# Prologue of the pipelined attention and cross-attention phase: hand-ordered first tiles across the engines, with new PSUM bank choices for the early score and projection tiles

A Trainium2 kernel in raw Bass, reviewed for correctness before it was run.

## The reference

~~~python
import numpy as np
import jax
import jax.numpy as jnp
def _softmax(x, axis=-1):
    return jax.nn.softmax(x, axis=axis)
def _gelu(x):
    return jax.nn.gelu(x, approximate=True)
def _silu(x):
    return jax.nn.silu(x)
def _sigmoid(x):
    return jax.nn.sigmoid(x)
def _layernorm(x, axis=-1, eps=1e-05):
    m = jnp.mean(x, axis=axis, keepdims=True)
    v = jnp.var(x, axis=axis, keepdims=True)
    return (x - m) / jnp.sqrt(v + eps)
def _scatter_add(tgt, idx, src, axis=0):
    return tgt.at[idx].add(src)
def _segment_sum(src, seg, n):
    return jax.ops.segment_sum(src, seg, n)
kernel_name = 'mk_decoder_preln_d1_seqx_r4_77c778'
def setup_inputs(seed: int=0):
    np.random.seed(seed)
    _w = jnp.asarray
    def _rec_inputs():
        import jax
        import jax.numpy as jnp
        _rk = jax.random.key(seed)
        x = 7.22e-05 + 1 * jax.random.normal(jax.random.fold_in(_rk, 1), (2, 1024, 256), jnp.float32)
        _lenS = 1024 - jax.random.randint(jax.random.fold_in(_rk, 7), (2,), 0, max(1, 1024 // 4) + 1, jnp.int32)
        _lenS2 = 154 - jax.random.randint(jax.random.fold_in(_rk, 8), (2,), 0, max(1, 154 // 4) + 1, jnp.int32)
        _ctx_1024P = jax.random.normal(jax.random.fold_in(_rk, 11), (2, 16, 256), jnp.float32)
        _ctx_1024c = jax.random.dirichlet(jax.random.fold_in(_rk, 511), 0.3 * jnp.ones((16,), jnp.float32), (2, 154))
        _ctx_1024t = jnp.einsum('bsk,bkd->bsd', _ctx_1024c, _ctx_1024P)
        _ctx_1024t = _ctx_1024t * jax.lax.rsqrt(jnp.mean(jnp.square(_ctx_1024t)) + 1e-12) * 0.953939
        ctx_1024 = 4.13588e-05 + 0.999923 * (_ctx_1024t + 0.3 * jax.random.normal(jax.random.fold_in(_rk, 611), (2, 154, 256), jnp.float32))
        return (x, ctx_1024)
    x, ctx_1024 = _rec_inputs()
    def _L0_attn_setup():
        import jax, jax.numpy as jnp
        import numpy as np
        D_MODEL = 256
        key = jax.random.key(seed)
        ks = jax.random.split(key, 7)
        scale = 1.0 / np.sqrt(D_MODEL)
        x = jax.random.normal(ks[0], (4, 1024, D_MODEL), dtype=jnp.float32)
        Wq = jax.random.uniform(ks[1], (D_MODEL, D_MODEL), jnp.float32, -scale, scale)
        bq = jax.random.uniform(ks[2], (D_MODEL,), jnp.float32, -scale, scale)
        Wk = jax.random.uniform(ks[3], (D_MODEL, D_MODEL), jnp.float32, -scale, scale)
        bk = jax.random.uniform(ks[4], (D_MODEL,), jnp.float32, -scale, scale)
        Wv = jax.random.uniform(ks[5], (D_MODEL, D_MODEL), jnp.float32, -scale, scale)
        bv = jax.random.uniform(ks[6], (D_MODEL,), jnp.float32, -scale, scale)
        return {'x': x, 'Wq': Wq, 'bq': bq, 'Wk': Wk, 'bk': bk, 'Wv': Wv, 'bv': bv}
    _L0_attn_all = _L0_attn_setup()
    _L0_attn_in = {k: v for k, v in _L0_attn_all.items() if k in ('Wq', 'bq', 'Wk', 'bk', 'Wv', 'bv')}
    del _L0_attn_all
    def _L0_xattn_setup():
        import jax, jax.numpy as jnp
        import numpy as np
        DIM = 256
        CTX_DIM = 256
        HEADS = 8
        DIM_HEAD = 64
        INNER = HEADS * DIM_HEAD
        EPS = 1e-05
        def _layer_norm(x, gamma, beta):
            mu = jnp.mean(x, axis=-1, keepdims=True)
            var = jnp.mean(jnp.square(x - mu), axis=-1, keepdims=True)
            return (x - mu) * jax.lax.rsqrt(var + EPS) * gamma + beta
        key = jax.random.key(seed)
        ks = jax.random.split(key, 8)
        b, n, m = (4, 512, 512)
        x = jax.random.normal(ks[0], (b, n, DIM), dtype=jnp.float32)
        context = jax.random.normal(ks[1], (b, m, CTX_DIM), dtype=jnp.float32)
        Wq = jax.random.normal(ks[2], (DIM, INNER), dtype=jnp.float32) / np.sqrt(DIM)
        Wkv = jax.random.normal(ks[3], (CTX_DIM, 2 * INNER), dtype=jnp.float32) / np.sqrt(CTX_DIM)
        Wout = jax.random.normal(ks[4], (INNER, DIM), dtype=jnp.float32) / np.sqrt(INNER)
        bout = jnp.zeros((DIM,), dtype=jnp.float32)
        g1 = jnp.ones((DIM,), dtype=jnp.float32)
        b1 = jnp.zeros((DIM,), dtype=jnp.float32)
        g2 = jnp.ones((CTX_DIM,), dtype=jnp.float32)
        b2 = jnp.zeros((CTX_DIM,), dtype=jnp.float32)
        return {'x': x, 'context': context, 'g1': g1, 'b1': b1, 'g2': g2, 'b2': b2, 'Wq': Wq, 'Wkv': Wkv, 'Wout': Wout, 'bout': bout}
    _L0_xattn_all = _L0_xattn_setup()
    _L0_xattn_in = {k: v for k, v in _L0_xattn_all.items() if k in ('g1', 'b1', 'g2', 'b2', 'Wq', 'Wkv', 'Wout', 'bout')}
    del _L0_xattn_all
    def _L0_ffn_setup():
        import jax, jax.numpy as jnp
        import numpy as np
        key = jax.random.key(seed)
        ks = jax.random.split(key, 5)
        B, T, D, E = (4, 512, 256, 8)
        inputs = jax.random.normal(ks[0], (B, T, D), dtype=jnp.float32)
        Wr = jax.random.normal(ks[1], (D, E), dtype=jnp.float32) * 0.02
        br = jnp.zeros((E,), dtype=jnp.float32)
        W1 = jax.random.normal(ks[2], (E, D, D), dtype=jnp.float32) * 0.02
        b1 = jnp.zeros((E, D), dtype=jnp.float32)
        W2 = jax.random.normal(ks[3], (E, D, D), dtype=jnp.float32) * 0.02
        b2 = jnp.zeros((E, D), dtype=jnp.float32)
        return {'inputs': inputs, 'Wr': Wr, 'br': br, 'W1': W1, 'b1': b1, 'W2': W2, 'b2': b2}
    _L0_ffn_all = _L0_ffn_setup()
    _L0_ffn_in = {k: v for k, v in _L0_ffn_all.items() if k in ('Wr', 'br', 'W1', 'b1', 'W2', 'b2')}
    del _L0_ffn_all
    return {'x': x, 'ctx_1024': ctx_1024, 'L0_attn_Wq': _L0_attn_in['Wq'], 'L0_attn_bq': _L0_attn_in['bq'], 'L0_attn_Wk': _L0_attn_in['Wk'], 'L0_attn_bk': _L0_attn_in['bk'], 'L0_attn_Wv': _L0_attn_in['Wv'], 'L0_attn_bv': _L0_attn_in['bv'], 'L0_xattn_g1': _L0_xattn_in['g1'], 'L0_xattn_b1': _L0_xattn_in['b1'], 'L0_xattn_g2': _L0_xattn_in['g2'], 'L0_xattn_b2': _L0_xattn_in['b2'], 'L0_xattn_Wq': _L0_xattn_in['Wq'], 'L0_xattn_Wkv': _L0_xattn_in['Wkv'], 'L0_xattn_Wout': _L0_xattn_in['Wout'], 'L0_xattn_bout': _L0_xattn_in['bout'], 'L0_ffn_Wr': _L0_ffn_in['Wr'], 'L0_ffn_br': _L0_ffn_in['br'], 'L0_ffn_W1': _L0_ffn_in['W1'], 'L0_ffn_b1': _L0_ffn_in['b1'], 'L0_ffn_W2': _L0_ffn_in['W2'], 'L0_ffn_b2': _L0_ffn_in['b2']}
def reference(x, ctx_1024, L0_attn_Wq, L0_attn_bq, L0_attn_Wk, L0_attn_bk, L0_attn_Wv, L0_attn_bv, L0_xattn_g1, L0_xattn_b1, L0_xattn_g2, L0_xattn_b2, L0_xattn_Wq, L0_xattn_Wkv, L0_xattn_Wout, L0_xattn_bout, L0_ffn_Wr, L0_ffn_br, L0_ffn_W1, L0_ffn_b1, L0_ffn_W2, L0_ffn_b2):
    import jax
    import jax.numpy as jnp
    def _L0_attn_ref(x, Wq, bq, Wk, bk, Wv, bv):
        import jax, jax.numpy as jnp
        import numpy as np
        D_MODEL = 256
        Q = jnp.einsum('bsd,de->bse', x, Wq) + bq
        K = jnp.einsum('bsd,de->bse', x, Wk) + bk
        V = jnp.einsum('bsd,de->bse', x, Wv) + bv
        scale = 1.0 / jnp.sqrt(jnp.asarray(x.shape[-1], x.dtype))
        scores = jnp.einsum('bqd,bkd->bqk', Q, K) * scale
        weights = jax.nn.softmax(scores, axis=-1)
        return jnp.einsum('bqk,bkd->bqd', weights, V)
    def _L0_xattn_ref(x, context, g1, b1, g2, b2, Wq, Wkv, Wout, bout):
        import jax, jax.numpy as jnp
        import numpy as np
        DIM = 256
        CTX_DIM = 256
        HEADS = 8
        DIM_HEAD = 64
        INNER = HEADS * DIM_HEAD
        EPS = 1e-05
        def _layer_norm(x, gamma, beta):
            mu = jnp.mean(x, axis=-1, keepdims=True)
            var = jnp.mean(jnp.square(x - mu), axis=-1, keepdims=True)
            return (x - mu) * jax.lax.rsqrt(var + EPS) * gamma + beta
        b, n, _ = x.shape
        m = context.shape[1]
        scale = DIM_HEAD ** (-0.5)
        xn = _layer_norm(x, g1, b1)
        cn = _layer_norm(context, g2, b2)
        q = xn @ Wq
        kv = cn @ Wkv
        k, v = jnp.split(kv, 2, axis=-1)
        q = q.reshape(b, n, HEADS, DIM_HEAD).transpose(0, 2, 1, 3)
        k = k.reshape(b, m, HEADS, DIM_HEAD).transpose(0, 2, 1, 3)
        v = v.reshape(b, m, HEADS, DIM_HEAD).transpose(0, 2, 1, 3)
        sim = jnp.einsum('bhid,bhjd->bhij', q, k) * scale
        attn = jax.nn.softmax(sim, axis=-1)
        out = jnp.einsum('bhij,bhjd->bhid', attn, v)
        out = out.transpose(0, 2, 1, 3).reshape(b, n, INNER)
        return out @ Wout + bout
    def _L0_ffn_ref(inputs, Wr, br, W1, b1, W2, b2):
        import jax, jax.numpy as jnp
        import numpy as np
        B, T, D = inputs.shape
        E = Wr.shape[1]
        x = inputs.reshape(B * T, D)
        N = x.shape[0]
        C = N // E
        logits = x @ Wr + br
        probs = jax.nn.softmax(logits, axis=-1)
        gate = jnp.max(probs, axis=-1, keepdims=True)
        idx = jnp.argmax(probs, axis=-1)
        mask = jax.nn.one_hot(idx, E, dtype=jnp.float32)
        pos = (jnp.cumsum(mask, axis=0) * mask).astype(jnp.int32)
        mask = mask * (pos < C).astype(jnp.float32)
        mask_flat = jnp.sum(mask, axis=-1, keepdims=True)
        gate = gate * mask_flat
        combine = (gate * mask_flat * jax.nn.one_hot(idx, E, dtype=jnp.float32))[..., None] * jax.nn.one_hot(pos, C, dtype=jnp.float32)
        dispatch = combine
        expert_in = jnp.einsum('nd,nec->ecd', x, dispatch)
        h = jax.nn.relu(jnp.einsum('ecd,edf->ecf', expert_in, W1) + b1[:, None, :])
        eo = jnp.einsum('ecf,efd->ecd', h, W2) + b2[:, None, :]
        out = jnp.einsum('ecd,nec->nd', eo, combine)
        return out.reshape(B, T, D)
    x = x + _L0_attn_ref(_layernorm(x, axis=-1), L0_attn_Wq, L0_attn_bq, L0_attn_Wk, L0_attn_bk, L0_attn_Wv, L0_attn_bv)
    x = x + _L0_xattn_ref(_layernorm(x, axis=-1), ctx_1024, L0_xattn_g1, L0_xattn_b1, L0_xattn_g2, L0_xattn_b2, L0_xattn_Wq, L0_xattn_Wkv, L0_xattn_Wout, L0_xattn_bout)
    x = x + _L0_ffn_ref(_layernorm(x, axis=-1), L0_ffn_Wr, L0_ffn_br, L0_ffn_W1, L0_ffn_b1, L0_ffn_W2, L0_ffn_b2)
    return x
_drawn_inputs = setup_inputs
def setup_inputs(seed=0):
    import zlib
    import numpy as np
    out = dict(_drawn_inputs(seed))
    spreads = {'L0_xattn_g1': (1.0, 0.2),
     'L0_xattn_b1': (0.0, 0.61),
     'L0_xattn_g2': (1.0, 0.2),
     'L0_xattn_b2': (0.0, 0.1),
     'L0_xattn_bout': (0.0, 0.1),
     'L0_ffn_br': (0.0, 0.562),
     'L0_ffn_b1': (0.0, 0.8),
     'L0_ffn_b2': (0.0, 0.531)}
    factors = {'L0_attn_Wq': 4.794,
     'L0_attn_bq': 8.0,
     'L0_attn_Wk': 4.695,
     'L0_attn_bk': 8.0,
     'L0_attn_Wv': 2.847,
     'L0_ffn_Wr': 4.062,
     'L0_ffn_W1': 8.0,
     'L0_ffn_W2': 8.0}
    for name, (base, spread) in spreads.items():
        noise = np.random.default_rng([zlib.crc32(name.encode()), seed]).standard_normal(out[name].shape)
        drawn = base * np.exp(spread * noise) if base else spread * noise
        out[name] = jnp.asarray(drawn.astype(out[name].dtype))
    for name, factor in factors.items():
        out[name] = (out[name] * factor).astype(out[name].dtype)
    return out
~~~

## The kernel before

This version passed the check below.

Parts that the change does not touch are left out, as marked.

~~~python
from contextlib import ExitStack
import concourse.bass as bass
from concourse import mybir
ALU = mybir.AluOpType
ACT = mybir.ActivationFunctionType
AX = mybir.AxisListType.X
F32 = mybir.dt.float32
F32R = mybir.dt.float32r
BF16 = mybir.dt.bfloat16
I32 = mybir.dt.int32
P = 128
B, S, D = 2, 1024, 256
M = 154
CT = 77
H, DH = 8, 64
E = 8
KB = D // P
TB = S // P
T = B * TB
N = B * S
CAP = N // E
REM = M - P
HG = 4
RK = HG * REM
NBLK = H + H // HG
HM = H * M
REC = D + 4
EPS = 1e-5
FAR = 4096.0
SIMG = [(0, 3), (3, 6), (6, 8)]
SLAB = 212800
OUT_SPLIT = 6
def at(off, n):
    return slice(off, off + n) if isinstance(off, int) else bass.ds(off, n)
def batch_of(t):
    return t // TB if isinstance(t, int) else (t >> 3).with_bounds(min_val=0, max_val=B - 1)
def known_zero(t):
    return isinstance(t, int) and t == 0
def build(nc, x, ctx_in, Wq, bq, Wk, bk, Wv, bv, g1, b1, g2, b2, WqX, Wkv, Wout, bout, Wr, br, W1, fb1, W2, fb2, out):
    X = x.rearrange("b (t p) d -> p (b t) d", p=P)
    OUT = out.rearrange("b s d -> (b s) d")
    slots = nc.dram_tensor("slots", [N, REC], F32)
# ... lines 43 to 45 left out
    with ExitStack() as whole:
        def sem(ctx, name):
            return ctx.enter_context(nc.semaphore(name))
        slab = whole.enter_context(nc.sbuf_tensor("slab", [P, SLAB], mybir.dt.uint8))
# ... lines 50 to 61 left out
        ps = whole.enter_context(nc.psum_tensor("ps", [P, 8, 512], F32))
# ... lines 63 to 68 left out
        KW_AT = end = (end + 31) // 32 * 32
        (KWh, KWl), end = lay(end, [(f"KW{s}", [P, B * KB * HM], F32R) for s in "hl"])
        VW_AT = end
        (VWh, VWl), end = lay(end, [(f"VW{s}", [P, B * NBLK * D], F32R) for s in "hl"])
        XR_AT = end
        (xr,), end = lay(end, [("xr", [P, T * D], F32)])
        XT_AT = end
        (xhTh, xhTl), end = lay(end, [(f"xhT{s}", [P, B * KB * S], F32R) for s in "hl"])
        V_AT = end
        (Vh, Vl), end = lay(end, [(f"V{s}", [P, T * D], F32R) for s in "hl"])
        V_END = end
        (GTh, GTl), TEMP = lay(end, [("GTh", [P, KB, 2 * P], F32R), ("GTl", [P, KB, 2 * P], F32R)])
        xr3 = xr[:].rearrange("p (t c) -> p t c", c=D)
        ROW = 4 * D
        slots_set = sem(whole, "slots_set")
        b1_ld = sem(whole, "b1_ld")
        b2_ld = sem(whole, "b2_ld")
        def keep_warm(n, bank):
            for _ in range(n):
                nc.tensor.matmul(ps[:, bank, 0:P], ones[:], ones[:], start=True, stop=True)
        def project_xh(bank, tokens_at):
            for k in range(KB):
                for d in range(KB):
# ... lines 92 to 95 left out
            return last
        def high_g(bank, k):
            return nc.scalar.activation(GTh[:, k, :], ps[:, bank, k * 2 * P:(k + 1) * 2 * P], ACT.Identity, bias=cb[:, k:k + 1], scale=1.0)
        def low_g(bank, k):
            return nc.vector.scalar_tensor_tensor(out=GTl[:, k, :], in0=ps[:, bank, k * 2 * P:(k + 1) * 2 * P], scalar=cb[:, k:k + 1],
                                                  in1=GTh[:, k, :].bitcast(F32), op0=ALU.add, op1=ALU.subtract)
# ... lines 102 to 124 left out
        with ExitStack() as ph:
# ... lines 126 to 129 left out
            Q = {n: sem(ph, "a_" + n) for n in names}
# ... lines 131 to 148 left out
            WARM = {("am", 0): 14, ("kv", 0): 18}
            VWG = [(0, 2), (1, 3), (4, 6), (5, 7)]
# ... lines 151 to 203 left out
            def _(pool):
# ... lines 205 to 242 left out
                for t in range(T):
# ... lines 244 to 253 left out
                    if t == 5:
                        split_lo(3)
                        g.memset(init[:], 0.0).then_inc(Q["init_done"], 1)
                        pool.wait_ge(Q["init_done"], 1)
                        g.iota(init[:, REC - 1:REC].bitcast(I32), pattern=[[0, 1]], base=int(FAR), channel_multiplier=0).then_inc(Q["init_done"], 1)
                        g.iota(tokens[:], pattern=[[P, T]], base=0, channel_multiplier=1).then_inc(Q["iota_done"], 1)
                    if t in (7, 10, 13):
# ... lines 261 to 475 left out
        PSC = D ** -0.5
        P2SC = DH ** -0.5
        with ExitStack() as ph:
# ... lines 479 to 518 left out
            Q = {n: sem(ph, n) for n in names}
            holes = [KW_AT, KW_AT + 4 * B * KB * HM, VW_AT, VW_AT + 4 * B * NBLK * D,
                     XT_AT, XT_AT + 4 * B * KB * S, V_AT, V_AT + 4 * T * D]
            W = {}
# ... lines 523 to 531 left out
            SPLIT = {T - 1: (5, 0), T: (2, 0), T + 1: (3, 2), T + 2: (2, 2)}
# ... lines 533 to 538 left out
            (P2z, P2rz), _ = lay(XT_AT + 4 * KB * S, [("P2_last", [P, HM], F32), ("P2r_last", [P, H, REM], F32)])
            (P2Thz,), _ = lay(XT_AT + 4 * (B + 1) * KB * S, [("P2Th_last", [P, NBLK * P], F32R)])
            (P2Tlz,), _ = lay(V_AT + TB * ROW, [("P2Tl_last", [P, NBLK * P], F32R)])
            (rec_last, idx_last), _ = lay(holes[1] + 4 * (E // 2) * KB * D, [("rec_last", [P, REC], F32), ("idx_last", [P, 1], I32)])
            (rec_last1, idx_last1, b1rows), end = lay(holes[0] + 4 * (E // 2) * KB * D, [
# ... lines 544 to 546 left out
            def rec_of(t):
                return {T - 2: rec_last1, T - 1: rec_last}.get(t, rec) if isinstance(t, int) else rec
            def idx_of(t):
                return {T - 2: idx_last1, T - 1: idx_last}.get(t, idx) if isinstance(t, int) else idx
            def p2_of(t):
                return (P2z, P2rz) if isinstance(t, int) and t == T - 1 else (P2, P2r)
            def p2t_of(t):
                return (P2Thz, P2Tlz) if isinstance(t, int) and t == T - 1 else (P2Th, P2Tl)
            def piece(i, part):
                e, n = order[i]
                return W[n, part, e // (E // 2)][:, e % (E // 2), :]
            block = ph.enter_context(nc.Block())
            BIG = ps[:].rearrange("p b n -> p (b n)")
            def bank(i):
                return ps[:, i, :]
            def out_bank(t):
                return bank(6 if isinstance(t, int) and t == T - 1 else 3)
            def z3_bank(t):
                return bank(5 if isinstance(t, int) and t == T - 1 else 4)
            def score_bank(t):
                return {1: 6, 2: 3}.get(t, 1) if isinstance(t, int) else 1
            def r3_of(t):
                return r3s[t - (T - 4) if isinstance(t, int) and t > T - 4 else 0]
            LOOP = (5, T - 1)
            def slots_of(eng, slot, first):
                for s in range(first, LOOP[0]):
                    slot(s, s % 2)
                with eng.Fori(*LOOP, 2) as s:
                    slot(s, 1)
                    slot(s + 1, 0)
                slot(LOOP[1], 1)
            def pairs(t):
                return t // 2 if isinstance(t, int) else t >> 1
            def live(t):
                return not isinstance(t, int) or 0 <= t < T
            @block.sync
            def _(sp):
# ... lines 584 to 588 left out
                def rows_out(t):
                    sp.wait_ge(Q["rec_x"], t + 1)
                    sp.dma_start(OUT[at(t * P, P), :], rec_of(t)[:, 0:D]).then_inc(Q["x2_out"], 16)
                with sp.Fori(0, TB) as t:
                    rows_out(t)
# ... lines 594 to 601 left out
                rows_out(T - 2)
                rows_out(T - 1)
                sp.wait_ge(Q["x2_out"], 16 * T)
            @block.tensor
            def _(pe):
                def mm(o, a, b, first=False, last=False):
                    return nc.tensor.matmul(o, a, b, start=first, stop=last)
                def product(o, a, b, first=True, last=True):
                    mm(o, a[0], b[0], first)
                    mm(o, a[0], b[1])
                    return mm(o, a[1], b[0], False, last)
                def project(t):
                    pe.wait_ge(Q["tp_lo"], 2 * (t - 1))
                    t_even = t if isinstance(t, int) else t.with_bounds(min_val=LOOP[0] + 1, max_val=T - 2)
                    project_xh(4, lambda d: at(batch_of(t) * ((KB - 1) * S) + d * S + t_even * P, 2 * P)).then_inc(Q["g_mm"], 1)
                def p_turn(t):
                    pe.wait_ge(Q["p_done"], t + 1)
                    if isinstance(t, int) and t + 1 >= T:
                        pe.wait_ge(Q["g_lo"], T // 2 - 1)
                    else:
                        if not isinstance(t, int) or t > 0:
                            pe.wait_ge(Q["g_lo"], pairs(t + 1))
                    if not isinstance(t, int) or t >= 3:
                        pe.wait_ge(Q["x2_done"], t - 2)
                    for n in range(TB):
                        last = nc.tensor.transpose(BIG[:, (3 * 4 + n) * P:(3 * 4 + n + 1) * P], Pr[:, n * P:(n + 1) * P], ident[:])
                        if n % 4 == 3:
                            last.then_inc(Q["tp_mm"], 1)
                def p2_turn(t):
                    if isinstance(t, int) and t == T - 1:
                        pe.wait_ge(Q["t2_lo"], 3 * (T - 1))
                    pe.wait_ge(Q["x1_done"], T if isinstance(t, int) and t + 2 > T else t + 2)
                    if not known_zero(t):
                        pe.wait_ge(Q["p_done"], T if isinstance(t, int) and t + 3 > T else t + 3)
                    for n in range(NBLK):
                        if n % 4 == 0:
                            pe.wait_ge(Q["p2_done"], 3 * t + n // 4 + 1)
                        if n < H:
                            src, rows = p2_of(t)[0][:, n * M:n * M + P], P
                        else:
                            h = (n - H) * HG
                            src = p2_of(t)[1][:, h:h + HG, :].rearrange("p h m -> p (h m)")
                            rows = RK
                        last = nc.tensor.transpose(BIG[0:rows, n * P:(n + 1) * P], src, ident[:])
                        if n % 4 == 3 or n == NBLK - 1:
                            last.then_inc(Q["t2_mm"], 1)
                def sim(t):
                    pe.wait_ge(Q["xn_lo"], t + 1)
                    b = batch_of(t)
                    for g in range(3):
                        if g == 2 and (not isinstance(t, int) or t >= 3):
                            pe.wait_ge(Q["q2_done"], t - 2)
                        n = (SIMG[g][1] - SIMG[g][0]) * M
                        if not known_zero(t):
                            pe.wait_ge(Q["exp2"], 3 * (t - 1) + g + 1)
                        for k in range(KB):
                            d = slice(k * P, (k + 1) * P)
                            o = at((b * KB + k) * HM + SIMG[g][0] * M, n)
                            last = product(bank(5 + g)[:, 0:n], (xnTh[:, d], xnTl[:, d]), (KWh[:, o], KWl[:, o]), k == 0, k == KB - 1)
                        last.then_inc(Q["sim_mm"], 1)
                def z3_turn(t):
                    pe.wait_ge(Q["z3_done"], t + 1)
                    pe.wait_ge(Q["tp_lo"], 2 * T if isinstance(t, int) and t + 4 > T else 2 * (t + 4))
                    for k in range(KB):
                        d = slice(k * P, (k + 1) * P)
                        last = nc.tensor.transpose(z3_bank(t)[:, d], z3[:, d], ident[:])
                    last.then_inc(Q["zt3_mm"], 1)
                def pv(t):
                    b = batch_of(t)
                    for n in range(TB):
                        if n % 4 == 0:
                            pe.wait_ge(Q["tp_lo"], 2 * t + n // 4 + 1)
                        if n == 0 and (not isinstance(t, int) or t >= 2):
                            pe.wait_ge(Q["t2_lo"], 3 * (t - 1) - 2)
                        c = slice(n * P, (n + 1) * P)
                        o = at((b * TB + n) * D, D)
                        last = product(bank(0)[:, 0:D], (PTh[:, c], PTl[:, c]), (Vh[:, o], Vl[:, o]), n == 0, n == TB - 1)
                    last.then_inc(Q["pv_mm"], 1)
                def logits(t):
                    if known_zero(t):
                        pe.wait_ge(Q["par_ld"], 80)
                    pe.wait_ge(Q["zt3_sb"], t + 1)
                    for k in range(KB):
                        last = mm(z3_bank(t)[:, 0:E], z3T[:, k * P:(k + 1) * P], wr[:, k, :], k == 0, k == KB - 1)
                    last.then_inc(Q["lg_mm"], 1)
                def scores(t, odd):
                    if not isinstance(t, int) or t > 1:
                        pe.wait_ge(Q["g_lo"], pairs(t))
                    if not isinstance(t, int) or t >= 3:
                        pe.wait_ge(Q["t2_lo"], 3 * (t - 2) if not isinstance(t, int) or t - 2 <= T else 3 * T)
                    b = batch_of(t)
                    c = slice(odd * P, (odd + 1) * P)
                    for h in range(2):
                        for k in range(KB):
                            o = at((b * KB + k) * S + h * 512, 512)
                            last = product(bank(score_bank(t) + h), (GTh[:, k, c], GTl[:, k, c]), (xhTh[:, o], xhTl[:, o]), k == 0, k == KB - 1)
                    last.then_inc(Q["s_mm"], 1)
                def count(t, sim_tile):
                    pe.wait_ge(Q["oh_done"], t + 1)
                    pe.wait_ge(Q["exp2"], 3 * T if isinstance(sim_tile, int) and sim_tile >= T else 3 * sim_tile + 3)
                    mm(bank(7)[:, 0:E], tri[:], oh[:], True, False)
                    mm(bank(7)[:, 0:E], ones[:], racc[:], False, True).then_inc(Q["cnt_mm"], 1)
                def outp(t, blocks):
                    b = batch_of(t)
                    o_bank = out_bank(t)
                    p2h, p2l = p2t_of(t)
                    for n in blocks:
                        if n == 0:
                            pe.wait_ge(Q["tp_lo"], 2 * T if isinstance(t, int) and t + 3 > T else 2 * (t + 3))
                        if n % 4 == 0:
                            pe.wait_ge(Q["t2_lo"], 3 * t + n // 4 + 1)
                        rows = P if n < H else RK
                        c = slice(n * P, (n + 1) * P)
                        o = at((b * NBLK + n) * D, D)
                        last = product(o_bank[:, 0:D], (p2h[0:rows, c], p2l[0:rows, c]), (VWh[0:rows, o], VWl[0:rows, o]),
                                       n == 0, n == NBLK - 1)
                    if NBLK - 1 in blocks:
                        last.then_inc(Q["out_mm"], 1)
                def z_turn(t):
                    pe.wait_ge(Q["zn_done"], t + 1)
                    if not known_zero(t):
                        pe.wait_ge(Q["exp2"], 3 * (t - 1) + 1)
                    for k in range(KB):
                        d = slice(k * P, (k + 1) * P)
                        last = nc.tensor.transpose(bank(5)[:, d], zn[:, d], ident[:])
                    last.then_inc(Q["zt_mm"], 1)
                def slot(s, odd):
                    if live(s - 3):
                        p2_turn(s - 3)
                    if live(s - 1):
                        p_turn(s - 1)
                    if live(s - 2):
                        sim(s - 2)
                    if live(s - 4):
                        z3_turn(s - 4)
                    if live(s - 1):
                        pv(s - 1)
                    if live(s - 4):
                        logits(s - 4)
                    scores(s, odd)
                    if live(s - 3):
                        outp(s - 3, range(OUT_SPLIT))
                    if live(s - 4):
                        count(s - 4, s - 2)
                    if live(s - 1):
                        z_turn(s - 1)
                    if odd and live(s + 1):
                        if live(s - 4):
                            pe.wait_ge(Q["lg_done"], s - 3)
                        project(s + 1)
                    if live(s - 3):
                        outp(s - 3, range(OUT_SPLIT, NBLK))
                scores(0, 0)
                scores(1, 1)
                p_turn(0)
                pv(0)
                project(2)
                keep_warm(24, 5)
                p_turn(1)
                keep_warm(12, 5)
                z_turn(0)
                pv(1)
                sim(0)
                scores(2, 0)
                z_turn(1)
                slots_of(pe, slot, 3)
                p2_turn(T - 3)
                p_turn(T - 1)
                sim(T - 2)
                z3_turn(T - 4)
                pv(T - 1)
                logits(T - 4)
                outp(T - 3, range(NBLK))
                z_turn(T - 1)
                count(T - 4, T - 2)
                keep_warm(16, 1)
                sim(T - 1)
                p2_turn(T - 2)
                z3_turn(T - 3)
                logits(T - 3)
                keep_warm(24, 3)
                outp(T - 2, range(4))
                p2_turn(T - 1)
                count(T - 3, T - 1)
                outp(T - 2, range(4, NBLK))
                outp(T - 1, range(NBLK))
                z3_turn(T - 2)
                logits(T - 2)
# ... lines 790 to 792 left out
                count(T - 1, T)
                keep_warm(40, 0)
            @block.scalar
            def _(act):
                a = nc.scalar.activation
                def p_hi(t):
                    for h in range(2):
                        act.wait_ge(Q["tp_mm"], 2 * t + h + 1)
                        a(PTh[:, h * 512:(h + 1) * 512], bank(3 + h), ACT.Copy).then_inc(Q["tp_hi"], 1)
                def p2_hi(t):
                    for g in range(3):
                        act.wait_ge(Q["t2_mm"], 3 * t + g + 1)
                        rows, n = (P, 512) if g < 2 else (RK, 256)
                        a(p2t_of(t)[0][0:rows, g * 512:g * 512 + n], bank(g)[0:rows, 0:n], ACT.Copy).then_inc(Q["t2_hi"], 1)
                def exp2(t):
                    for g in range(3):
                        act.wait_ge(Q["nb2_done"], 3 * t + g + 1)
                        for n in range(*SIMG[g]):
                            o = (n - SIMG[g][0]) * M
                            last = a(p2_of(t)[0][:, n * M:(n + 1) * M], bank(5 + g)[:, o:o + M], ACT.Exp, bias=nb2[:, n:n + 1], scale=P2SC,
                                     accum_out=ss2[:, n:n + 1])
                        last.then_inc(Q["exp2"], 1)
                def record(t):
                    if not known_zero(t) and rec_of(t) is rec:
                        act.wait_ge(Q["scattered"], 16 * t)
                        act.wait_ge(Q["x2_out"], 16 * t)
                    act.wait_ge(Q["mv3_done"], t + 1)
                    a(rec_of(t)[:, 0:D + 1], x2s[:, 0:D + 1], ACT.Copy).then_inc(Q["rec_x"], 1)
                def gate(t):
                    act.wait_ge(Q["nmx3_done"], t + 1)
                    if not known_zero(t):
                        act.wait_ge(Q["gate_done"], t)
                    a(e8, lg, ACT.Exp, bias=nmx3, scale=1.0, accum_out=se).then_inc(Q["e8_done"], 1)
                def exps(t):
                    act.wait_ge(Q["s_nb"], t + 1)
                    if not known_zero(t):
                        act.wait_ge(Q["tp_mm"], 2 * t)
                        act.wait_ge(Q["rs_done"], t)
                    o = score_bank(t) * 512
                    a(Pr[:], BIG[:, o:o + S], ACT.Exp, bias=nb, scale=PSC, accum_out=ssum).then_inc(Q["p_done"], 1)
                def xn_hi(t):
                    act.wait_ge(Q["zt_mm"], t + 1)
                    a(xnTh[:], bank(5)[:, 0:D], ACT.Copy).then_inc(Q["xn_hi"], 1)
                def g_hi(t):
                    act.wait_ge(Q["g_mm"], pairs(t))
                    for k in range(KB):
                        last = high_g(4, k)
                    last.then_inc(Q["g_hi"], 1)
                def weights_hi(s):
                    for share in shares[s]:
                        for i in share:
                            e, n = order[i]
                            act.wait_ge(w_ld[n, e // (E // 2)], 16)
                            a(piece(i, 0), piece(i, 2), ACT.Copy).then_inc(w_hi, 1)
                def slot(s, odd):
                    if live(s - 3):
                        p2_hi(s - 3)
                    if live(s - 1):
                        p_hi(s - 1)
                    if live(s - 2):
                        exp2(s - 2)
                    if live(s - 4):
                        record(s - 4)
                        gate(s - 4)
                    exps(s)
                    if live(s - 1):
                        xn_hi(s - 1)
                    if odd and live(s + 1):
                        g_hi(s + 1)
                exps(0)
                p_hi(0)
                exps(1)
                g_hi(2)
                p_hi(1)
                xn_hi(0)
                exp2(0)
                exps(2)
                xn_hi(1)
                slots_of(act, slot, 3)
                p2_hi(T - 3)
                p_hi(T - 1)
                weights_hi(T - 1)
                exp2(T - 2)
                record(T - 4)
                gate(T - 4)
                xn_hi(T - 1)
                weights_hi(T)
                exp2(T - 1)
                p2_hi(T - 2)
                record(T - 3)
                gate(T - 3)
                weights_hi(T + 1)
                p2_hi(T - 1)
                weights_hi(T + 2)
                record(T - 2)
# ... lines 888 to 891 left out
            def _(pool):
# ... lines 893 to 899 left out
                pool.wait_ge(Q["par_ld"], 80)
                def affine(t):
                    pool.wait_ge(Q["v1_done"], t + 1)
                    g.tensor_tensor(r1, v1, mhalf[:, 0:1], ALU.pow).then_inc(Q["r1_done"], 1)
# ... lines 904 to 906 left out
                    g.tensor_tensor(zn[:], zn[:], b1b[:], ALU.add).then_inc(Q["zn_done"], 1)
                def residual(t):
                    g.tensor_tensor(xr[:, at(t * D, D)], x1s[:], boutb[:], ALU.add).then_inc(Q["xb_done"], 1)
                def norm(t):
                    pool.wait_ge(Q["rs2_done"], t + 1)
                    p2, p2r = p2_of(t)
# ... lines 913 to 927 left out
                def weights_lo(s):
                    for i in shares[s][0]:
                        pool.wait_ge(w_hi, i + 1)
                        g.tensor_tensor(piece(i, 1), piece(i, 2), piece(i, 0).bitcast(F32), ALU.subtract).then_inc(w_pool, 1)
                def slot(s, odd):
                    if live(s - 1):
                        affine(s - 1)
                    if live(s - 2):
                        norm(s - 2)
                    if live(s - 1):
                        residual(s - 1)
                    if live(s - 4):
                        scatter(s - 4)
                    if live(s - 3):
                        rstd3(s - 3)
                slots_of(pool, slot, 1)
                weights_lo(T - 1)
                affine(T - 1)
                norm(T - 2)
                residual(T - 1)
                rstd3(T - 3)
                scatter(T - 4)
                weights_lo(T)
                norm(T - 1)
                weights_lo(T + 1)
                scatter(T - 3)
                rstd3(T - 2)
                rstd3(T - 1)
# ... lines 956 to 960 left out
            def _(dve):
                v = nc.vector
                def p_lo(t):
                    for h in range(2):
                        dve.wait_ge(Q["tp_hi"], 2 * t + h + 1)
                        c = slice(h * 512, (h + 1) * 512)
                        v.tensor_tensor(PTl[:, c], bank(3 + h), PTh[:, c].bitcast(F32), ALU.subtract).then_inc(Q["tp_lo"], 1)
                    v.reciprocal(rs, ssum).then_inc(Q["rs_done"], 1)
                def x2_p2lo(t, p):
                    def p2_lo(g):
                        if live(p):
                            dve.wait_ge(Q["t2_hi"], 3 * p + g + 1)
                            rows, n = (P, 512) if g < 2 else (RK, 256)
                            c = slice(g * 512, g * 512 + n)
                            p2h, p2l = p2t_of(p)
                            v.tensor_tensor(p2l[0:rows, c], bank(g)[0:rows, 0:n], p2h[0:rows, c].bitcast(F32), ALU.subtract).then_inc(Q["t2_lo"], 1)
                    if live(t):
                        dve.wait_ge(Q["out_mm"], t + 1)
                        dve.wait_ge(Q["xb_done"], t + 1)
                        if not known_zero(t):
                            dve.wait_ge(Q["rec_x"], t)
                            dve.wait_ge(Q["z3_done"], t)
                        v.tensor_tensor(x2s[:, 0:D], out_bank(t)[:, 0:D], xr[:, at(t * D, D)], ALU.add).then_inc(Q["x2_done"], 1)
                        dve.wait_ge(Q["x2_done"], t + 1)
                        dve.nop(nofuse=True)
# ... lines 986 to 995 left out
                    p2_lo(2)
                def max2(t):
                    for g in range(3):
                        dve.wait_ge(Q["sim_mm"], 3 * t + g + 1)
                        h0, h1 = SIMG[g]
                        v.tensor_reduce(mx2[:, h0:h1], bank(5 + g)[:, 0:(h1 - h0) * M].rearrange("p (h m) -> p h m", m=M), AX,
                                        ALU.max).then_inc(Q["max2"], 1)
                        dve.wait_ge(Q["max2"], 3 * t + g + 1)
                        v.tensor_scalar(nb2[:, h0:h1], mx2[:, h0:h1], -P2SC, None, ALU.mult).then_inc(Q["nb2_done"], 1)
                def z3t_copy(t):
                    dve.wait_ge(Q["zt3_mm"], t + 1)
                    v.tensor_copy(z3T[:], z3_bank(t)[:, 0:D]).then_inc(Q["zt3_sb"], 1)
                def x1_route1(t, r):
                    if live(t):
                        dve.wait_ge(Q["pv_mm"], t + 1)
# ... lines 1011 to 1035 left out
                    if live(t):
                        dve.wait_ge(Q["mv1_done"], t + 1)
                        v.tensor_scalar(v1, mv1[:, 1:2], 1.0 + EPS, EPS * EPS, ALU.mult, ALU.add).then_inc(Q["v1_done"], 1)
                def zee(t):
                    dve.wait_ge(Q["r1_done"], t + 1)
                    if not known_zero(t):
                        dve.wait_ge(Q["zt_mm"], t)
                    v.tensor_scalar(zn[:], x1s[:], mv1[:, 0:1], r1, ALU.subtract, ALU.mult).then_inc(Q["z_done"], 1)
                def recip2(t):
                    dve.wait_ge(Q["exp2"], 3 * t + 3)
                    v.reciprocal(rs2, ss2).then_inc(Q["rs2_done"], 1)
                def route2(t):
                    dve.wait_ge(Q["e8_done"], t + 1)
                    v.scalar_tensor_tensor(out=w8, in0=e8, scalar=1.0, in1=desc[:], op0=ALU.is_ge, op1=ALU.mult).then_inc(Q["w8_done"], 1)
                    dve.wait_ge(Q["rec_x"], t + 1)
                    v.tensor_copy(rec_of(t)[:, REC - 1:REC].bitcast(I32), tokens[:, at(t, 1)]).then_inc(Q["token_set"], 1)
                    gt = rec_of(t)[:, D + 2:D + 3]
                    v.reciprocal(gt, se).then_inc(Q["gate_done"], 1)
# ... lines 1054 to 1058 left out
                    v.tensor_tensor(rec_of(t)[:, D + 1:D + 2], r3_of(t), gt, ALU.mult).then_inc(Q["rg_done"], 1)
                def smax(t):
                    dve.wait_ge(Q["s_mm"], t + 1)
                    o = score_bank(t) * 512
                    v.tensor_reduce(mx, BIG[:, o:o + S], AX, ALU.max).then_inc(Q["s_max"], 1)
                    dve.wait_ge(Q["s_max"], t + 1)
                    ut = u[:, at(t, 1)]
                    v.tensor_tensor(sh, mx, ut, ALU.add).then_inc(Q["s_sh"], 1)
                    dve.wait_ge(Q["s_sh"], t + 1)
                    v.tensor_scalar(nb, sh, ut, -PSC, ALU.subtract, ALU.mult).then_inc(Q["s_nb"], 1)
                def place(t):
# ... lines 1070 to 1081 left out
                    dve.wait_ge(Q["slot_done"], t + 1)
                    dve.wait_ge(Q["rg_done"], t + 1)
                    dve.wait_ge(Q["racc_done"], t + 1)
                    if not known_zero(t):
                        dve.wait_ge(Q["idx_read"], t)
                    v.tensor_copy(idx_of(t)[:], slot_at).then_inc(Q["idx_done"], 1)
                def xn_lo(t):
                    dve.wait_ge(Q["xn_hi"], t + 1)
                    v.tensor_tensor(xnTl[:], bank(5)[:, 0:D], xnTh[:].bitcast(F32), ALU.subtract).then_inc(Q["xn_lo"], 1)
                def g_lo(t):
                    dve.wait_ge(Q["g_hi"], pairs(t))
                    for k in range(KB):
                        last = low_g(4, k)
                    last.then_inc(Q["g_lo"], 1)
                def zee3(t):
                    dve.wait_ge(Q["r3_done"], t + 1)
                    v.tensor_scalar(z3[:], x2s[:, 0:D], x2s[:, D:D + 1], r3_of(t), ALU.subtract, ALU.mult).then_inc(Q["z3_done"], 1)
                def weights_lo(s, part=slice(None)):
                    for i in shares[s][1][part]:
                        dve.wait_ge(w_hi, i + 1)
                        v.tensor_tensor(piece(i, 1), piece(i, 2), piece(i, 0).bitcast(F32), ALU.subtract)
                def head(s):
                    x2_p2lo(s - 4, s - 3)
                    if live(s - 4):
                        zee3(s - 4)
                    p_lo(s - 1)
                    max2(s - 2)
                    if live(s - 4):
                        z3t_copy(s - 4)
                def rest(s, odd):
                    x1_route1(s - 1, s - 4)
                    recip2(s - 2)
                    zee(s - 1)
                    if live(s - 4):
                        route2(s - 4)
                    smax(s)
                    if live(s - 4):
                        place(s - 4)
                    xn_lo(s - 1)
                    if odd and live(s + 1):
                        g_lo(s + 1)
                smax(0)
                p_lo(0)
                smax(1)
                x1_route1(0, T)
                g_lo(2)
                zee(0)
                p_lo(1)
                xn_lo(0)
                x1_route1(1, T)
                max2(0)
                zee(1)
                recip2(0)
                smax(2)
                xn_lo(1)
                head(3)
                rest(3, 1)
                head(4)
                rest(4, 0)
                head(5)
                with dve.Fori(*LOOP, 2) as s:
                    rest(s, 1)
                    head(s + 1)
                    rest(s + 1, 0)
                    head(s + 2)
                rest(T - 1, 1)
                x2_p2lo(T - 4, T - 3)
                zee3(T - 4)
                p_lo(T - 1)
                max2(T - 2)
                z3t_copy(T - 4)
                x1_route1(T - 1, T - 4)
                recip2(T - 2)
                zee(T - 1)
                route2(T - 4)
                x2_p2lo(T - 3, T)
                xn_lo(T - 1)
                place(T - 4)
                zee3(T - 3)
                weights_lo(T)
                max2(T - 1)
                z3t_copy(T - 3)
                recip2(T - 1)
                x1_route1(T, T - 3)
                x2_p2lo(T, T - 2)
                route2(T - 3)
                weights_lo(T + 1)
                x2_p2lo(T, T - 1)
                place(T - 3)
                x2_p2lo(T - 2, T)
                weights_lo(T + 2, slice(0, 1))
                zee3(T - 2)
                x2_p2lo(T - 1, T)
                z3t_copy(T - 2)
                zee3(T - 1)
# ... lines 1177 to 1184 left out
        with ExitStack() as ph:
# ... lines 1186 to 1199 left out
            R = {n: sem(ph, "e_" + n) for n in names}
            block = ph.enter_context(nc.Block())
            def steps(slot):
                for s in range(E + 1):
                    slot(s)
# ... lines 1205 to 1213 left out
            def _(pe):
# ... lines 1215 to 1245 left out
                def second(e):
# ... lines 1247 to 1251 left out
                    for i in range(2):
# ... lines 1253 to 1256 left out
                        last.then_inc(R["o_mm"], 1)
                def slot(s):
                    if here(s):
                        first(s)
# ... lines 1261 to 1269 left out
            def _(act):
# ... lines 1271 to 1280 left out
                def turned(e):
                    act.wait_ge(R["xt_mm"], e + 1)
                    a(dTh[e % 2][:], ps[:, e % 2, :].rearrange("p (k c) -> p k c", k=KB), ACT.Copy).then_inc(R["dt_hi"], 1)
                def slot(s):
                    j = s % 2
                    if here(s):
# ... lines 1287 to 1307 left out
            def _(dve):
# ... lines 1309 to 1313 left out
                def turned(e):
                    j = e % 2
                    dve.wait_ge(R["dt_hi"], e + 1)
                    v.tensor_tensor(dTl[j][:], ps[:, j, :].rearrange("p (k c) -> p k c", k=KB), dTh[j][:].bitcast(F32),
                                    ALU.subtract).then_inc(R["dt_lo"], 1)
                def slot(s):
                    if here(s):
                        j = s % 2
# ... lines 1322 to 1361 left out
_INS = ["x", "ctx_1024", "L0_attn_Wq", "L0_attn_bq", "L0_attn_Wk", "L0_attn_bk", "L0_attn_Wv", "L0_attn_bv", "L0_xattn_g1",
        "L0_xattn_b1", "L0_xattn_g2", "L0_xattn_b2", "L0_xattn_Wq", "L0_xattn_Wkv", "L0_xattn_Wout", "L0_xattn_bout",
        "L0_ffn_Wr", "L0_ffn_br", "L0_ffn_W1", "L0_ffn_b1", "L0_ffn_W2", "L0_ffn_b2"]
def kernel(**inputs):
# ... lines 1366 to 1370 left out
    for name in _INS:
        a = np.ascontiguousarray(inputs[name])
        arrays[f"in_{name}"] = a
        args.append(nc.dram_tensor(f"in_{name}", a.shape, mybir.dt.from_np(a.dtype), kind="ExternalInput").ap())
    args.append(nc.dram_tensor("out_rows", (B, S, D), F32, kind="ExternalOutput").ap())
# ... lines 1376 to 1379 left out
~~~

## The change

The change shortens the fill of the software pipeline in the second phase. The projection for tiles 2 and 3 goes to bank 5, so it need not wait for the first transposed probabilities to leave bank 4, and the scores of tile 2 return to banks 1 and 2 and are issued one half at a time. Slot 3 is unrolled by hand on the tensor, scalar and vector engines and interleaved with the earlier tiles, and the Pool engine runs `norm(0)` before `affine(1)`. Real work replaces the warm-up matmuls that used to fill the gaps.

~~~diff
--- before.py
+++ after.py
@@ -563,9 +563,11 @@
                 return bank(6 if isinstance(t, int) and t == T - 1 else 3)
             def z3_bank(t):
                 return bank(5 if isinstance(t, int) and t == T - 1 else 4)
             def score_bank(t):
-                return {1: 6, 2: 3}.get(t, 1) if isinstance(t, int) else 1
+                return 6 if isinstance(t, int) and t == 1 else 1
+            def g_bank(t):
+                return 5 if isinstance(t, int) and t == 2 else 4
             def r3_of(t):
                 return r3s[t - (T - 4) if isinstance(t, int) and t > T - 4 else 0]
             LOOP = (5, T - 1)
             def slots_of(eng, slot, first):
@@ -610,11 +612,12 @@
                     mm(o, a[0], b[0], first)
                     mm(o, a[0], b[1])
                     return mm(o, a[1], b[0], False, last)
                 def project(t):
-                    pe.wait_ge(Q["tp_lo"], 2 * (t - 1))
+                    if g_bank(t) == 4:
+                        pe.wait_ge(Q["tp_lo"], 2 * (t - 1))
                     t_even = t if isinstance(t, int) else t.with_bounds(min_val=LOOP[0] + 1, max_val=T - 2)
-                    project_xh(4, lambda d: at(batch_of(t) * ((KB - 1) * S) + d * S + t_even * P, 2 * P)).then_inc(Q["g_mm"], 1)
+                    project_xh(g_bank(t), lambda d: at(batch_of(t) * ((KB - 1) * S) + d * S + t_even * P, 2 * P)).then_inc(Q["g_mm"], 1)
                 def p_turn(t):
                     pe.wait_ge(Q["p_done"], t + 1)
                     if isinstance(t, int) and t + 1 >= T:
                         pe.wait_ge(Q["g_lo"], T // 2 - 1)
@@ -630,10 +633,9 @@
                 def p2_turn(t):
                     if isinstance(t, int) and t == T - 1:
                         pe.wait_ge(Q["t2_lo"], 3 * (T - 1))
                     pe.wait_ge(Q["x1_done"], T if isinstance(t, int) and t + 2 > T else t + 2)
-                    if not known_zero(t):
-                        pe.wait_ge(Q["p_done"], T if isinstance(t, int) and t + 3 > T else t + 3)
+                    pe.wait_ge(Q["p_done"], T if isinstance(t, int) and t + 3 > T else t + 3)
                     for n in range(NBLK):
                         if n % 4 == 0:
                             pe.wait_ge(Q["p2_done"], 3 * t + n // 4 + 1)
                         if n < H:
@@ -683,20 +685,21 @@
                     pe.wait_ge(Q["zt3_sb"], t + 1)
                     for k in range(KB):
                         last = mm(z3_bank(t)[:, 0:E], z3T[:, k * P:(k + 1) * P], wr[:, k, :], k == 0, k == KB - 1)
                     last.then_inc(Q["lg_mm"], 1)
-                def scores(t, odd):
+                def scores(t, odd, halves=range(2)):
                     if not isinstance(t, int) or t > 1:
                         pe.wait_ge(Q["g_lo"], pairs(t))
                     if not isinstance(t, int) or t >= 3:
                         pe.wait_ge(Q["t2_lo"], 3 * (t - 2) if not isinstance(t, int) or t - 2 <= T else 3 * T)
                     b = batch_of(t)
                     c = slice(odd * P, (odd + 1) * P)
-                    for h in range(2):
+                    for h in halves:
                         for k in range(KB):
                             o = at((b * KB + k) * S + h * 512, 512)
                             last = product(bank(score_bank(t) + h), (GTh[:, k, c], GTl[:, k, c]), (xhTh[:, o], xhTl[:, o]), k == 0, k == KB - 1)
-                    last.then_inc(Q["s_mm"], 1)
+                    if 1 in halves:
+                        last.then_inc(Q["s_mm"], 1)
                 def count(t, sim_tile):
                     pe.wait_ge(Q["oh_done"], t + 1)
                     pe.wait_ge(Q["exp2"], 3 * T if isinstance(sim_tile, int) and sim_tile >= T else 3 * sim_tile + 3)
                     mm(bank(7)[:, 0:E], tri[:], oh[:], True, False)
@@ -718,9 +721,11 @@
                     if NBLK - 1 in blocks:
                         last.then_inc(Q["out_mm"], 1)
                 def z_turn(t):
                     pe.wait_ge(Q["zn_done"], t + 1)
-                    if not known_zero(t):
+                    if known_zero(t):
+                        pe.wait_ge(Q["g_lo"], pairs(2))
+                    else:
                         pe.wait_ge(Q["exp2"], 3 * (t - 1) + 1)
                     for k in range(KB):
                         d = slice(k * P, (k + 1) * P)
                         last = nc.tensor.transpose(bank(5)[:, d], zn[:, d], ident[:])
@@ -753,19 +758,27 @@
                         outp(s - 3, range(OUT_SPLIT, NBLK))
                 scores(0, 0)
                 scores(1, 1)
                 p_turn(0)
+                project(2)
                 pv(0)
-                project(2)
-                keep_warm(24, 5)
+                scores(2, 0, (0,))
                 p_turn(1)
-                keep_warm(12, 5)
                 z_turn(0)
+                scores(2, 0, (1,))
+                sim(0)
                 pv(1)
-                sim(0)
-                scores(2, 0)
+                p_turn(2)
+                p2_turn(0)
+                pv(2)
                 z_turn(1)
-                slots_of(pe, slot, 3)
+                outp(0, range(OUT_SPLIT))
+                sim(1)
+                scores(3, 1)
+                z_turn(2)
+                project(4)
+                outp(0, range(OUT_SPLIT, NBLK))
+                slots_of(pe, slot, 4)
                 p2_turn(T - 3)
                 p_turn(T - 1)
                 sim(T - 2)
                 z3_turn(T - 4)
@@ -835,9 +848,9 @@
                     a(xnTh[:], bank(5)[:, 0:D], ACT.Copy).then_inc(Q["xn_hi"], 1)
                 def g_hi(t):
                     act.wait_ge(Q["g_mm"], pairs(t))
                     for k in range(KB):
-                        last = high_g(4, k)
+                        last = high_g(g_bank(t), k)
                     last.then_inc(Q["g_hi"], 1)
                 def weights_hi(s):
                     for share in shares[s]:
                         for i in share:
@@ -860,16 +873,22 @@
                     if odd and live(s + 1):
                         g_hi(s + 1)
                 exps(0)
                 p_hi(0)
+                g_hi(2)
                 exps(1)
-                g_hi(2)
                 p_hi(1)
                 xn_hi(0)
+                exps(2)
                 exp2(0)
-                exps(2)
+                p_hi(2)
+                p2_hi(0)
                 xn_hi(1)
-                slots_of(act, slot, 3)
+                exp2(1)
+                exps(3)
+                xn_hi(2)
+                g_hi(4)
+                slots_of(act, slot, 4)
                 p2_hi(T - 3)
                 p_hi(T - 1)
                 weights_hi(T - 1)
                 exp2(T - 2)
@@ -939,9 +958,13 @@
                     if live(s - 4):
                         scatter(s - 4)
                     if live(s - 3):
                         rstd3(s - 3)
-                slots_of(pool, slot, 1)
+                slot(1, 1)
+                norm(0)
+                affine(1)
+                residual(1)
+                slots_of(pool, slot, 3)
                 weights_lo(T - 1)
                 affine(T - 1)
                 norm(T - 2)
                 residual(T - 1)
@@ -1090,9 +1113,9 @@
                     v.tensor_tensor(xnTl[:], bank(5)[:, 0:D], xnTh[:].bitcast(F32), ALU.subtract).then_inc(Q["xn_lo"], 1)
                 def g_lo(t):
                     dve.wait_ge(Q["g_hi"], pairs(t))
                     for k in range(KB):
-                        last = low_g(4, k)
+                        last = low_g(g_bank(t), k)
                     last.then_inc(Q["g_lo"], 1)
                 def zee3(t):
                     dve.wait_ge(Q["r3_done"], t + 1)
                     v.tensor_scalar(z3[:], x2s[:, 0:D], x2s[:, D:D + 1], r3_of(t), ALU.subtract, ALU.mult).then_inc(Q["z3_done"], 1)
@@ -1122,21 +1145,28 @@
                         g_lo(s + 1)
                 smax(0)
                 p_lo(0)
                 smax(1)
+                g_lo(2)
                 x1_route1(0, T)
-                g_lo(2)
                 zee(0)
                 p_lo(1)
                 xn_lo(0)
+                smax(2)
+                max2(0)
+                recip2(0)
                 x1_route1(1, T)
-                max2(0)
                 zee(1)
-                recip2(0)
-                smax(2)
+                p_lo(2)
+                x2_p2lo(T, 0)
+                x1_route1(2, T)
                 xn_lo(1)
-                head(3)
-                rest(3, 1)
+                max2(1)
+                recip2(1)
+                zee(2)
+                smax(3)
+                xn_lo(2)
+                g_lo(4)
                 head(4)
                 rest(4, 0)
                 head(5)
                 with dve.Fori(*LOOP, 2) as s:
~~~

## The check

The check is the build for the chip, then a run in the instruction-level simulator with its race detector on. The run must end, and the outputs must be finite and agree with the reference within bounds. The ways it can end:

A. it passes
B. a data race: two accesses to the same memory (SBUF, PSUM or DRAM) that nothing orders, a PSUM bank conflict among them
C. a semaphore race: a wait that different increments can meet, or an increment or clear that is not ordered with a wait and can change what the wait sees
D. deadlock or hang: instructions wait on each other for ever, whether the build finds the cycle, the simulator stops, or the run times out
E. NaN or inf turns up in an output or on the way
F. wrong values: finite, but they differ from the reference by more than the check allows
G. a read of memory that was never written or still holds another tile's data, or an access out of bounds
H. the build refuses the kernel: no space, an operand or instruction that the hardware rules do not allow, or a check of the builder such as low-precision accumulation
I. the chip stops the program with an error

## The review, before the run

Here T = 16 and `LOOP` is (5, 15). Only tiles 0 to 4 of the prologue change order; slot 4, the loops and the tail keep their code.

**Bank 5 (new home of `project(2)`).** PE writes all 512 columns. ACT reads them in `g_hi(2)` after `g_mm` >= 1, and DVE reads them in `g_lo(2)` after `g_hi` >= 1. The next writer, `z_turn(0)`, has the new wait `pe.wait_ge(Q["g_lo"], pairs(2))`, which is 1. Then `sim(0)` waits `xn_lo` >= 1, `z_turn(1)` waits `exp2` >= 1, `sim(1)` waits `xn_lo` >= 2 and `exp2` >= 1, and `z_turn(2)` waits `exp2` >= 4. No two engines overlap in the bank.

**Banks 3 and 4.** `project(2)` drops its `tp_lo` wait, which used to protect `p_turn(1)` as well. `pv(0)` now stands before `p_turn(1)` and waits `tp_lo` >= 2, so `p_lo(0)` has finished. `pv(1)` waits `tp_lo` >= 4 before `p_turn(2)`. `outp(0, ...)` and `project(4)` wait `tp_lo` >= 6. The group of `outp(0)` stays open in bank 3 across `sim(1)`, `scores(3)`, `z_turn(2)` and `project(4)`, which use banks 5–7, 1–2, 5 and 4. No start flag clears it.

**Banks 1 and 2.** Half 0 of `scores(2)` follows `p_turn(0)`, which waited `p_done` >= 1, so `exps(0)` has finished reading. Only half 1 increments `s_mm`, so it reaches 3 once both halves are written. `p2_turn(0)` overwrites these banks and now waits `p_done` >= 3 unconditionally. `scores(3)` waits `t2_lo` >= 3.

**Bank 0.** `pv(1)` follows `z_turn(0)`, whose `zn_done` depends on `x1_route1(0)`. `p2_turn(0)` waits `x1_done` >= 2. `pv(2)` waits `t2_lo` >= 1.

**Banks 6 and 7.** `sim(0)` follows `p_turn(1)`, which waited `p_done` >= 2, so `exps(1)` is done.

**SBUF reuse.**
- GTh/GTl: each new pair is written after `project`, which stands behind all earlier scores; `scores(3)` precedes `project(4)`.
- PTh/PTl: `pv(t-1)` precedes `p_turn(t)` for t = 1, 2, 3.
- xnTh/xnTl: `sim(0)` precedes `z_turn(1)`, and `sim(1)` precedes `z_turn(2)`.
- P2: `p2_turn(0)` precedes `sim(1)`, so `exp2(1)` cannot overwrite unread data. `recip2(0)` precedes `max2(1)`, which covers `ss2`; `p2_done` covers `rs2`.
- `nb`: `smax(2)` follows `p_lo(1)`, and `smax(3)` follows `p_lo(2)`; each is behind the previous `exps`.
- `rs`: each `x1_route1(t)` still precedes `p_lo(t+1)`.
- `zn`: `zee(1)` and `zee(2)` wait `zt_mm` >= 1 and 2.

**Deadlock trace.** `scores(0)`, `smax(0)`, `exps(0)`, `p_turn(0)`, `project(2)`, `g_hi(2)` and `g_lo(2)` run in that dependency order. `smax(1)` precedes `g_lo(2)` and needs only `s_mm` = 2. `pv(0)`, `x1_route1(0)`, `affine(0)`, `zee(0)` and `z_turn(0)` follow. Then `sim(0)`, `max2(0)`, `exp2(0)`, `recip2(0)` and `norm(0)` run, and none of them needs `affine(1)`, so the Pool swap closes no cycle. `pv(1)` feeds `x1_route1(1)`, `affine(1)` and `zee(1)`; DVE then reaches `p_lo(2)` and `x2_p2lo(T, 0)`, which releases `pv(2)`. `x1_route1(2)` precedes `xn_lo(1)`, but it needs `pv(2)` and no `sim(1)`. `scores(3)`, `smax(3)`, `exps(3)`, `z_turn(2)`, `xn_lo(2)` and `project(4)` then close at `g_lo` = 2, as slot 4 expects.

**Counts and numerics.** Each tile is handled once per engine, and the tensor, scalar and vector engines resume at slot 4, Pool at slot 3. The dynamic `g_bank` gives 4. Summation order within every product is unchanged.

**Least trust.** The omitted middle of `x1_route1`: `x1_route1(2)` overwrites `x1s`, which `residual(1)` reads on Pool. It must wait on `xb_done`. The old `x1_route1(1)` had no implied ordering after `residual(0)` either, so an explicit wait very probably exists.

Chances: A 88%, B 5%, C 1%, D 3%, E 0.5%, F 1%, G 0.5%, H 0.5%, I 0.5%.
Forecast: A.

## The result

The version passed the check.

## Which parts matter

Each of these was run through the same check:

- the change without its part at lines 694 to 722 (from `for h in range(2):`) of the kernel before: failed with a data race ("PsumBankConflict: PSUM bank conflict (core 0): DVE READ(ps) and the earlier PE WRITE(ps) both use PSUM bank 1, partitions 0-31, and nothing orders them: the earlier instruction is PE instruction #504 and engine DVE is only synchronized with PE instructions through #498. Two engines may not access one 2048-byte PSUM bank within the same 32-partition quadrant at the same time, reads included and whether or not their bytes overlap (here partitions 0-127 on PE and 0-127 on DVE): the bank is one single-ported RAM per partition and the hardware does not arbitr")

## Why

The run that passed shows that the new prologue order holds. One ablation shows which part carries weight, and the rest is read from the code.

**Split scores, banks 1 and 2.** `scores(2, 0, (0,))` and `scores(2, 0, (1,))` together must count as one tile. Two lines do that: `for h in halves:` limits each call to its own bank, and `if 1 in halves:` lets only the second call increment `s_mm`. With `scores(0)` and `scores(1)` before them, `s_mm` reaches 3 only when both halves are written. `smax(2)` waits for exactly that: `dve.wait_ge(Q["s_mm"], t + 1)`.

The run without the part at lines 694 to 722 decides this place. There the `halves` argument remains but is ignored, so each call writes both banks and increments `s_mm`. The count is 3 after the first call, and `smax(2)` is free to read while the second call writes bank 1 again. The tool named bank 1, a DVE read and an earlier PE write. `xn_lo(0)`, just before `smax(2)` on DVE, orders DVE behind `z_turn(0)` but not behind the matmuls after it. That fits the short distance from #498 to #504, though the numbering of PE instructions is not shown. The extra count would also have met the `s_mm` waits of later `smax` calls one tile early (by reading; the message does not show it).

**Bank 5.** The left-out part also held the new wait of `z_turn(0)`, `pe.wait_ge(Q["g_lo"], pairs(2))`. By reading, it is a repetition. Both `scores(2, 0, (0,))` and `p_turn(1)` stand before `z_turn(0)` on PE, and both already wait `g_lo` >= 1. The conflict reported was in bank 1, which agrees, but the wait was never left out alone.

Moving the projection to bank 5 needed other edits to go with it. `high_g(g_bank(t), k)` on ACT and `low_g(g_bank(t), k)` on DVE must name the same bank as PE; one left at 4 would read the wrong data (not run). The old `keep_warm(24, 5)` right after `project(2)` would have written bank 5 while ACT and DVE read it, and it is removed (not run).

**Banks 1 and 2 under `p2_turn(0)`.** Its ten 128-column blocks cover bank 0, bank 1 and half of bank 2. Tile 2's scores now lie in banks 1 and 2, so `exps(2)` must finish first. The unconditional `p_done` wait asks for 3, but `p_turn(2)` stands just before on PE and already waits `p_done` >= 3. Order and wait agree. By reading, `p2_turn(0)` is held a second way: its `p2_done` wait appears to follow `exp2(0)` through `recip2(0)` and `norm(0)`, whose middle is left out, and ACT now runs `exps(2)` before `exp2(0)`. So the new wait looks like a repetition here (it was never left out alone).

**Banks 3 and 4.** `project(2)` no longer writes bank 4, so it needs no `tp_lo`. `pv(0)` waits `tp_lo` >= 2 before `p_turn(1)`, and `pv(1)` waits 4 before `p_turn(2)`. `outp(0, ...)` and `project(4)` wait 6.

**Joining slot 4.** PE, ACT and DVE have each handled tile 3's scores, tile 2's `z_turn` chain and their share of the `project(4)`, `g_hi(4)`, `g_lo(4)` chain by hand. `g_lo` is 2 when slot 4's `p_turn(3)` asks for `pairs(4)`. Pool resumes at slot 3 after `norm(0)`, `affine(1)` and `residual(1)`, so no tile is done twice or skipped.

The evidence does not settle which of the remaining new waits are needed, since each was either kept in both runs or left out together with the scores edit. Part of `x1_route1`, with any waits around `x1s`, is left out; the passing run covers it.

## On a chip

No run on a chip is shown. The PSUM page of the Trainium skill says that a collision of two engines in one bank and quadrant is not arbitrated: it raises an error and can give wrong data, so the orderings above are what a chip run would rest on. The gain in time from filling the prologue with real work is not shown by this check either.

## The review in hindsight

The forecast was right. The step that decided it was the bank-by-bank walk with real semaphore values, above all "Only half 1 increments `s_mm`, so it reaches 3 once both halves are written". That is the place which the ablation showed to be load-bearing.

At least two steps are true but name a wait that repeats an earlier one, and one is loosely worded. For bank 5 the review leans on "the new wait" of `z_turn(0)`, yet `scores(2, 0, (0,))` and `p_turn(1)` stand earlier on PE with the same `g_lo` condition. For banks 1 and 2 it credits the unconditional `p_done` wait, although `p_turn(2)` has already waited for 3. It also writes that `pv(0)` "now stands before `p_turn(1)`", but it stood there in the old order too. None of these changes the result; they blur which lines hold the order.

The place of least trust, `x1_route1` and `x1s`, was a fair guess where lines are left out, and the passing run closed it.

## What to carry to other kernels

When one step is split into several calls and the waits count one increment per tile, check that the completion semaphore is raised once per tile and only by the call that finishes it; the run with this part left out raced in a PSUM bank. When a tile moves to another bank, follow the bank on every engine that touches it. The PSUM page asks for ordering by bank and quadrant, reads included, so list for each bank the last access of each engine and the wait that holds back the next access by another engine.
